# A change to a kernel

A Trainium2 kernel in raw Bass. Each change is traced through the code before it is run; then its result is given, and at the end why.

## The kernel

This version passes the check below. Parts that the changes do not touch are left out, as marked.

~~~python
from contextlib import ExitStack
import concourse.bass as bass
from concourse import mybir
F32 = mybir.dt.float32
F32R = mybir.dt.float32r
I32 = mybir.dt.int32
I16 = mybir.dt.int16
ALU = mybir.AluOpType
ACT = mybir.ActivationFunctionType
AX_X = mybir.AxisListType.X
P = 128
EPS = 1e-5
class Pos:
    def __init__(self, k, i=None, step=0):
        self.k, self.i, self.step = k, i, step
    def __add__(self, n):
        return Pos(self.k + n, self.i, self.step)
    def times(self, a, b=0):
        c = a * self.k + b
        return c if self.i is None else self.i * (a * self.step) + c
    def div(self, n):
        assert self.step % n == 0
        return Pos(self.k // n, self.i, self.step // n)
    def mod(self, n):
        assert self.step % n == 0
        return self.k % n
def wait(eng, sem, value):
    if not isinstance(value, int) or value > 0:
        eng.wait_ge(sem, value)
def gnn_moe_kernel(nc, x, src, dst, etype, basis, att, gate_w, root, bias,
                   moe_gate_wT, moe_gate_b, w1T, sb1, rb1, w2T, sb2, rb2, out):
    N, H = x.shape
# ... lines 33 to 39 left out
    NT = N // P + 1
    TAIL = N - P
    NG = NT // 2
    assert N % P and NT == 2 * NG + 1 and NT % 8 == 7
    PW = 2 * P
    NPAIR = (E + R * (PW - 1)) // PW
    ET = 2 * NPAIR
    assert NPAIR % 2 == 1
    ER, EC = 125, E // 125
    ISUB = 120 // NB
    BP = NB * ISUB
# ... lines 51 to 63 stand in the diff
    src_rows = nc.dram_tensor("src_rows", (ET, P), I16, kind="Internal").ap()
    w_dram = [nc.dram_tensor(f"w_dram{l}", (R * ISUB, P, H), F32, kind="Internal").ap() for l in range(2)]
    ctx = ExitStack()
    with ctx:
        base = nc.sbuf_base + (-nc.sbuf_base) % 64
        top = [base]
        def place(name, shape, dt=F32, at=None):
# ... lines 71 to 73 left out
            if at is None:
# ... lines 75 to 80 left out
        ones_lower = sb("ones_lower", [P, PW])
        ones, lower = ones_lower[:, 0:P], ones_lower[:, P:PW]
        before = sb("before", [P, P])
        gatew = [sb(f"gatew{l}", [P, R, H]) for l in range(2)]
        bias_b = [sb(f"bias_b{l}", [P, H]) for l in range(2)]
# ... lines 86 to 89 left out
        dst_slot = sb("dst_slot", [P, ET], I32)
        src_slot = sb("src_slot", [P, ET])
        src_row16 = sb("src_row16", [ET, P], I16)
        scat_slot = sb("scat_slot", [P, ET], I32)
        dups = sb("dups", [P, ET])
        trash_f = sb("trash_f", [P, ET])
        keep = sb("keep", [P, ET])
# ... lines 97 to 120 left out
        fill_rec = sb("fill_rec", [P, ET, 2], I32)
        zeros = sb("zeros", [P, H])
# ... lines 123 to 142 left out
        assert a6 <= a4 and e3 <= a3 <= e4
        late = max(e4, a4)
        top[0] = late
# ... lines 146 to 149 left out
        row_src = sb("row_src", [P, ET * P], I16)
        stage0, s1 = place("stage0", [P, KC, H], at=m_at)
        assert s1 <= top[0]
        xy_at = top[0]
        xin = sb("xin", [P, 4, 2, H])
        yout = sb("yout", [P, 2, 2, H])
        stage_w1, s3 = place("stage_w1", [P, KC, FH], at=xy_at)
        stage_w2, s4 = place("stage_w2", [P, FC, H], at=s3)
        assert s4 <= top[0]
# ... lines 159 to 162 left out
        xn_e = sb("xn_e", [P, 4, H])
        eh, el = sb("eh", [P, 2, H], F32R), sb("el", [P, 2, H], F32R)
        same = sb("same", [P, 2, 2, PW], F32R)
        msg = sb("msg", [P, 4, H])
        stage1, s2 = place("stage1", [P, KC, H], at=xe_at)
        assert s2 <= top[0]
        scratch = sb("scratch", [P, H])
        assert top[0] <= nc.sbuf_usable_end, (top[0], nc.sbuf_usable_end)
        th, tl = (th_a, th_b), (tl_a, tl_b)
        top[0] = late
        xr = sb("xr", [P, 2, QT, H])
        assert top[0] <= root2_end
# ... lines 175 to 194 left out
        pr = sb("pr", [P, QT, NE])
# ... lines 196 to 201 left out
        assert top[0] <= nc.sbuf_usable_end, (top[0], nc.sbuf_usable_end)
        bank = [ctx.enter_context(nc.psum_tensor(f"bank{i}", [P, 512], F32)) for i in range(8)]
        tpb, outb, wb, cnt = bank[0:2], bank[2:4], bank[4:6], bank[6]
        downb = [*wb, *tpb]
        def sem(name):
            return ctx.enter_context(nc.semaphore(name))
# ... lines 208 to 213 left out
        s_zero_rows = sem("trash_rows_zeroed")
# ... lines 215 to 231 left out
        s_norm = sem("tile_normalised")
        s_tp = sem("transposed")
        s_hi = sem("hi_written")
        s_lo = sem("lo_written")
        s_mm = sem("product_done")
# ... lines 237 to 242 stand in the diff
        s_gate = sem("gate_logit")
        s_sig = sem("gate_value")
        s_eh = sem("gated_hi")
        s_el = sem("gated_lo")
        s_scat = [sem(f"scattered{j}") for j in range(2)]
# ... lines 248 to 256 left out
        s_rs = sem("pair_rstd")
# ... lines 258 to 293 left out
        s_dn = sem("down_done")
        s_oe = sem("out_written")
        s_ost = [sem(f"out_stored{i}") for i in range(4)]
        def wait_apart(eng, sem, value):
            wait(eng, sem, value)
# ... lines 299 to 312 stand in the diff
                self.layer = LAYER[phase]
                self.T = t + START[phase]
                self.n = t + NODES_BEFORE[phase]
                self.g = t.div(2)
                self.gg = t.div(2) + (NG + 1) * self.layer
        class Pair:
            def __init__(self, phase, u):
                self.phase, self.u = phase, u
                self.layer = LAYER[phase]
                self.T = START[phase] + 2 * u
                self.U = PAIRS_BEFORE[phase] + u
                self.e = 2 * self.U
                self.two = 2 * (self.U % 2)
                self.own = 1 - u % 2
        def scattered(eng, layer):
            for j in range(2):
                eng.wait_ge(s_scat[j], 16 * NPAIR * (layer + 1))
        def pair_at(phase, u):
            return Pair(phase, u) if 0 <= u < NPAIR else None
        def later(st, ahead):
            if st.t.i is not None:
                return Step(st.phase, st.t + ahead)
# ... lines 335 to 342 stand in the diff
            for t in range(8):
                step(Step(phase, Pos(t)))
# ... lines 345 to 352 stand in the diff
            return st.t.div(2) + CS * st.layer
        def pair_rows(table, g, tiles):
            if tiles == 1:
                return table[TAIL:N, :].rearrange("(p j) d -> p j d", j=1)
            pairs = table[0:2 * P * NG, :].rearrange("(g p j) d -> g p j d", p=P, j=2)
# ... lines 358 to 363 stand in the diff
            for q in range(4):
                group(Pos(q))
            with eng.Fori(1, NQ // 4 - 1) as i:
                for k in range(4):
                    group(Pos(k, i, 4))
            for q in range(NQ - 4, NQ):
                group(Pos(q))
        def tiles_of(q):
            return QLAST if q.i is None and q.k == NQ - 1 else QT
        def missing(q):
            return q.i is None and q.k >= NQ
        block = ctx.enter_context(nc.Block())
        @block.sync
        def _(sp):
            def load_pair(phase, g):
                gg = g + (NG + 1) * LAYER[phase]
                tiles = 1 if g.i is None and g.k == NG else 2
                table = x if phase == SA else y1
                sp.dma_start(xin[:, gg.mod(4), 0:tiles, :], pair_rows(table, g, tiles)).then_inc(s_xin[gg.mod(4)], 16)
            def load_basis(layer, c):
                rows = basis[layer].rearrange("b (s i) o -> (b s) i o", s=ISUB)
                sl = slice(4 * c.k, 4 * c.k + 4) if c.i is None else bass.ds(c.times(4), 4)
                cg = c + CS * layer
                for q in (slice(0, BMAIN), slice(BMAIN, BP)):
                    sp.dma_start(basis_t[q, cg.mod(2), :, :], rows[q, sl, :]).then_inc(s_bin[cg.mod(2)], 16)
            def store_w(layer, u):
                ug = u + CS // 2 * layer
                wait(sp, s_wv, ug.times(2, 2))
                rows = w_dram[layer].rearrange("m (u c j) o -> u j m c o", c=2, j=4)
                for j in range(4):
                    if u.i is None:
                        dst_rows = rows[u.k, j]
                    else:
                        dst_rows = rows[bass.ds(u.times(1), 1), j].rearrange("u m c o -> m (u c) o")
                    sp.dma_start(dst_rows, wevac[32 * j:32 * j + R * ISUB, ug.mod(2), :, :]).then_inc(s_wst[ug.mod(2)], 16)
# ... lines 399 to 411 stand in the diff
                        else:
                            wait(sp, s_tp, st.T.times(1, 2))
                        load_pair(st.phase, st.g + 4)
                    if (st.t.i is not None or st.t.k > 1):
                        store_pair(st.phase, st.g + (-1))
                if c is not None:
                    if st.t.i is not None or st.t.k < 2 * CS - 4:
                        wait(sp, s_w, c.times(1, 1))
                        load_basis(st.layer, st.t.div(2) + 2)
                    if st.t.mod(4) == 3:
                        store_w(st.layer, st.t.div(4))
                if st.t.i is None and st.t.k in (2 * CS - 3, 2 * CS + 1):
                    first, last = (0, EARLY) if st.t.k < 2 * CS else (EARLY, CS)
                    for i in range(2):
                        sp.wait_ge(s_wst[i], 64 * (CS // 4 * st.layer + last // 4))
                    if st.layer:
                        sp.wait_ge(s_mm, C0)
                    rows = slice(4 * first, 4 * last)
                    sp.dma_start(wrl[rows, :, :].bitcast(F32),
                                 w_dram[st.layer].rearrange("m i o -> i m o")[rows]).then_inc(s_wl, 16)
            def store_pair(phase, g):
                gg = g + (NG + 1) * LAYER[phase]
                tiles = 1 if g.i is None and g.k == NG else 2
                n = g.times(2, tiles + NODES_BEFORE[phase])
# ... lines 436 to 451 stand in the diff
                sp.dma_start(t[:], a.rearrange("(p c) -> p c", p=ER)).then_inc(s_edges, 16)
            load_pair(SA, Pos(0))
            sp.dma_start(stage0[:], root[0].rearrange("(k p) o -> p k o", p=P)).then_inc(s_root[0], 16)
            for l in range(2):
                sp.dma_start(bias_b[l][:], bias[l].rearrange("(a d) -> a d", a=1).to_broadcast([P, H])).then_inc(s_small, 16)
                for s in range(R):
                    sp.dma_start(gatew[l][:, s, :], gate_w[l][s].rearrange("d a -> a d").to_broadcast([P, H])).then_inc(s_small, 16)
            for g in range(1, 4):
                load_pair(SA, Pos(g))
            for c in range(2):
                load_basis(0, Pos(c))
# ... lines 463 to 471 stand in the diff
            for c in range(1, FC):
                sp.dma_start(b1[:, c:c + 1], rb1[2 * c - 2:2 * c, :].rearrange("e (f a) -> (e f) a", a=1)).then_inc(s_sm2, 16)
            for i in range(3):
                sp.dma_start(b2[i * NR2:i * NR2 + NE, :], rb2).then_inc(s_sm2, 16)
                sp.dma_start(b2[i * NR2 + NE:(i + 1) * NR2, :], sb2).then_inc(s_sm2, 16)
            walk(sp, SA, step)
            flush_stores(SA)
            for c in range(2):
                load_basis(1, Pos(c))
            walk(sp, SC, step)
            flush_stores(SC)
            load_experts()
            def q_rows(table, q):
                if q.i is None and q.k == NQ - 1:
                    return table[N - QLAST * P:N, :].rearrange("(p j) d -> p j d", j=QLAST)
                groups = table[0:QT * P * (NQ - 1), :].rearrange("(q p j) d -> q p j d", p=P, j=QT)
                if q.i is None:
                    return groups[q.k]
                return groups[bass.ds(q.times(1), 1)].rearrange("q p j d -> p (q j) d")
            def q_tiles(q):
                return QLAST if q.i is None and q.k == NQ - 1 else QT
            def load_group(q):
                if q.i is None and q.k >= NQ:
# ... lines 495 to 497 left out
            def load_z(q):
                n = q_tiles(q)
                wait(sp, s_ost[q.mod(4)], q.div(4).times(16))
# ... lines 501 to 517 left out
            def group(q):
                if q.i is not None or q.k > 0:
# ... lines 520 to 526 left out
        def _(pool):
            pool.memset(ident[:], 0.0).then_inc(s_pool, 1)
            pool.memset(ones[:], 1.0).then_inc(s_pool, 1)
            pool.memset(zeros[:], 0.0).then_inc(s_pool, 1)
# ... lines 531 to 570 left out
            def rstd_of(r, m, mean, var, key, index, done):
                n = r.shape[-1]
                pool.tensor_scalar(r, var, EPS, None, ALU.add).then_inc(key, 1)
# ... lines 574 to 579 left out
            def pair_rstd(g):
                s, n = g.mod(4), 1 if g.i is None and g.k == NG else 2
                wait_apart(pool, s_ag, g.times(2, n))
                rstd_of(rstd[:, s, 0:n], nmr[:, s, 0:n], mv[:, s, 0:n, 0], mv[:, s, 0:n, 1], s_rs,
                        g, s_stat)
            for g in range(4):
                pair_rstd(Pos(g))
# ... lines 587 to 589 left out
            for g in range(4, pairs_done):
                pair_rstd(Pos(g))
# ... lines 592 to 595 left out
            pair_rstd(Pos(pairs_done))
# ... lines 597 to 599 left out
            pair_rstd(Pos(pairs_done + 1))
# ... lines 601 to 603 left out
            turn_g = TURN_AT // 2 + 3
            for g in range(pairs_done + 2, turn_g):
                pair_rstd(Pos(g))
            pool.wait_ge(s_row16, 1)
            pool.dma_start(src_rows, src_row16[:]).then_inc(s_srow, 16)
            pair_rstd(Pos(turn_g))
# ... lines 610 to 612 left out
            pool.dma_start(row_src[:],
                           src_rows.rearrange("(a t) p -> a (t p)", a=1).to_broadcast([P, ET * P])).then_inc(s_srcb, 16)
            def gather(pr):
                for e, t in ((pr.e, 2 * pr.u), (pr.e + 1, 2 * pr.u + 1)):
                    wait(pool, s_xn, e - 5)
                    pool.indirect_dma_start(out=gx[:, e % 6, :], out_offset=None, in_=x if pr.phase == SB else y1,
                                            in_offset=bass.IndirectOffsetOnAxis(ap=dst_slot[:, t:t + 1], axis=0))\
                        .then_inc(s_gx[e % 6], 16)
            def scatter(pr):
# ... lines 622 to 630 stand in the diff
                    pool.wait_ge(s_msg, e + 1)
                    pool.indirect_dma_start(out=y1 if pr.phase == SB else z,
                                            out_offset=bass.IndirectOffsetOnAxis(ap=scat_slot[:, t:t + 1], axis=0),
                                            in_=msg[:, e % 4, :], in_offset=None, compute_op=ALU.add)\
                        .then_inc(s_scat[e % 2], 16)
# ... lines 636 to 639 left out
            def ahead(phase, u):
                a4, a5 = pair_at(phase, u + 4), pair_at(phase, u + 5)
                if a5 and a5.u > 2:
                    gather(a5)
                if phase == SB and a4:
                    edge_root(a4)
            def edges(phase):
                for u in range(NPAIR):
                    if u:
# ... lines 649 to 664 stand in the diff
                ahead(SD, u)
            edges(SD)
            scattered(pool, 1)
            def group(q):
                if not missing(q + 3):
# ... lines 670 to 677 left out
            def add_x(q):
                n = tiles_of(q)
                wait(pool, s_zin[q.mod(4)], q.div(4).times(16, 16))
                wait(pool, s_xr[q.mod(2)], q.div(2).times(16, 16))
                zq = zr[:, q.mod(4), 0:n, :]
                pool.tensor_tensor(zq, zq, xr[:, q.mod(2), 0:n, :], ALU.add).then_inc(s_zx, 1)
# ... lines 684 to 688 left out
            walk_groups(pool, group)
        @block.scalar
        def _(act):
            act.wait_ge(s_root[0], 16)
            act.activation(root1h[:], stage0[:], ACT.Copy).then_inc(s_rooth, 1)
# ... lines 694 to 700 stand in the diff
                wait(act, s_tp, st.T.times(1, 1))
                wait(act, s_mm, st.T.times(1, -1))
                s = st.T.mod(2)
                f = ACT.Relu if st.phase == SC else ACT.Copy
                act.activation(th_a[:, s, :], tpb[s][:], f).then_inc(s_hi, 1)
            def edge_hi(pr):
                for b in range(2):
                    wait(act, s_tp, pr.T + b + 1)
                    wait(act, s_mm, pr.T - 2)
                    act.activation(th[pr.own][:, b, :], tpb[(pr.T + b) % 2][:], ACT.Copy).then_inc(s_hi, 1)
            def edge_xn(pr):
                for e in (pr.e, pr.e + 1):
                    s = e % 4
                    wait(act, s_el, e - 3)
                    if pr.phase == SB:
                        wait(act, s_est, pr.U + 1)
                        act.activation(xn_e[:, s, :], gx[:, e % 6, :], ACT.Identity, bias=enmr[:, s, :],
# ... lines 718 to 723 stand in the diff
                wait(act, s_gate, pr.e + 2)
                act.activation(gate[:, s:s + 2], logit[:, s:s + 2], ACT.Sigmoid).then_inc(s_sig, 1)
                wait(act, s_sig, pr.U + 1)
                if pr.u:
                    wait(act, s_tp, pr.T)
                for j in range(2):
                    act.activation(eh[:, j, :], xn_e[:, s + j, :], ACT.Copy, scale=gate[:, s + j:s + j + 1]).then_inc(s_eh, 1)
            def message(pr, j):
                e = pr.e + j
                wait(act, s_mm, pr.T + j + 1)
                wait(act, s_scat[j], 16 * (pr.U - 1))
                act.activation(msg[:, e % 4, :], outb[(pr.T + j) % 2][:], ACT.Copy).then_inc(s_msg, 1)
            def w_evac(c):
                u = c.div(2)
                wait(act, s_w, c.times(1, 1))
                if c.mod(2) == 0:
                    wait(act, s_wst[u.mod(2)], u.div(2).times(64))
                act.activation(wevac[:, u.mod(2), c.mod(2), :], wb[c.mod(2)][:], ACT.Copy).then_inc(s_wv, 1)
            def w_hi(layer, m):
                act.wait_ge(s_wl, 32 * (layer + 1))
# ... lines 744 to 752 left out
            def pair_step(phase, u):
                a1, a2, a3 = (pair_at(phase, u + n) for n in (1, 2, 3))
                if u > 0:
                    message(Pair(phase, u - 1), 1)
# ... lines 757 to 762 left out
                if u >= 0:
                    message(Pair(phase, u), 0)
                if phase == SD and u >= NPAIR - 5:
                    n = 2 * (u - (NPAIR - 5))
                    expert_hi(n)
                    expert_hi(n + 1)
            def step(st):
                a1, a2 = later(st, 1), later(st, 2)
                lead = lead_in(st)
                if a1:
# ... lines 773 to 778 stand in the diff
                if st.t.i is None:
                    if st.phase == SA and st.t.k == 1:
                        act.wait_ge(s_root[1], 16)
                        act.activation(root2h[:], stage1[:], ACT.Copy).then_inc(s_rooth, 1)
                    if W_SPLIT_AT <= st.t.k < W_SPLIT_AT + R * ISUB // 2:
                        for m in range(2):
                            w_hi(st.layer, 2 * (st.t.k - W_SPLIT_AT) + m)
                if lead:
                    pair_step(*lead)
            norm(Step(SA, Pos(0)))
            norm(Step(SA, Pos(1)))
            hi(Step(SA, Pos(0)))
# ... lines 791 to 797 stand in the diff
                pair_step(SD, u)
            message(Pair(SD, NPAIR - 1), 1)
            scattered(act, 1)
            def q_norm(q):
                n = tiles_of(q)
# ... lines 803 to 814 left out
            def gelu(q, c):
# ... lines 816 to 819 left out
                act.activation(gel[:, u % 2, 0:n], outb[u % 2][:, 0:n], ACT.Gelu,
# ... lines 821 to 869 left out
        def _(pe):
            def product(out_ap, hi_t, lo_t, hi_m, lo_m, ks, start=True, stop=True):
                ks = list(ks)
                for k in ks:
                    for a, b in ((hi_t, hi_m), (lo_t, hi_m), (hi_t, lo_m)):
                        first = start and k == ks[0] and a is hi_t and b is hi_m
                        last = stop and k == ks[-1] and b is lo_m
                        ins = pe.matmul(out_ap, a(k), b(k), start=first, stop=last)
                return ins
            pe.wait_ge(s_const, 1)
            pe.wait_ge(s_cnt, 1)
            pe.matmul(cnt[0:ER, 0:1], before[0:ER, 0:ER], e_scan[:, EC - 1:EC], start=True, stop=True)
            pe.matmul(cnt[:, 1:2], ones[0:ER, :], e_scan[:, EC - 1:EC], start=True, stop=True).then_inc(s_cnt, 1)
# ... lines 883 to 889 stand in the diff
                    if st.t.mod(2) == 0:
                        wait(pe, s_xin[st.gg.mod(4)], st.gg.div(4).times(16, 16))
                    source = xin[:, st.gg.mod(4), st.t.mod(2), :]
                for k in range(KC):
                    ins = pe.transpose(tpb[s][:, k * P:(k + 1) * P], source[:, k * P:(k + 1) * P], ident[:])
                ins.then_inc(s_tp, 1)
            def edge_turn(pr):
                wait(pe, s_same, 2 * pr.U + 2)
                wait(pe, s_el, pr.e + 2)
                for b in range(2):
                    wait(pe, s_lo, pr.T + b - 1)
                    for k in (2 * b, 2 * b + 1):
                        o = tpb[(pr.T + b) % 2][:, (k % 2) * PW:(k % 2 + 1) * PW]
                        for j in range(2):
                            m = same[:, pr.U % 2, j, :]
                            pe.matmul(o, eh[:, j, k * P:(k + 1) * P], m, start=j == 0, stop=False)
                            ins = pe.matmul(o, el[:, j, k * P:(k + 1) * P], m, start=False, stop=j == 1)
                    ins.then_inc(s_tp, 1)
# ... lines 908 to 915 stand in the diff
                product(outb[s][:], lambda k: th_a[:, s, k * P:(k + 1) * P], lambda k: tl_a[:, s, k * P:(k + 1) * P],
                        lambda k: rh[:, k, :], lambda k: rl[:, k, :], range(KC)).then_inc(s_mm, 1)
            def edge_multiply(pr):
                wait(pe, s_lo, pr.T + 2)
                r = pe.value_load(rel[0:1, pr.u:pr.u + 1], min_val=0, max_val=R - 1)
                def w(t):
                    return lambda k: t[:, bass.ds(r * ISUB + k, 1), :].rearrange("p m o -> p (m o)")
                for j in range(2):
# ... lines 924 to 930 stand in the diff
            def w_rows(c, layer):
                wait(pe, s_bin[c.mod(2)], c.div(2).times(32, 32))
                wait(pe, s_wv, c.times(1, -1))
                for j in range(4):
                    ins = pe.matmul(wb[c.mod(2)][32 * j:32 * j + 32, :], att_block[layer][:], basis_t[:, c.mod(2), j, :],
                                    start=True, stop=True, tile_position=(0, 32 * j))
                ins.then_inc(s_w, 1)
            def step(st):
                a1 = later(st, 1)
                lead = lead_in(st)
                if st.phase == SA and st.t.i is None and st.t.k == TURN_AT:
                    pe.wait_ge(s_slots, 2)
                    pe.transpose(bank[7][0:ET, 0:P], src_slot[:], ident[:]).then_inc(s_turned, 1)
                if a1:
                    transpose(a1)
                if lead and lead[1] == -1:
                    edge_turn(Pair(lead[0], 0))
                if st.t.i is None and st.t.k == 0:
                    pe.wait_ge(s_rootl, st.layer + 1)
                multiply(st)
                c = w_step(st)
                if c is not None:
                    w_rows(c, st.layer)
            def pair_step(phase, u):
                a1 = pair_at(phase, u + 1)
                if a1:
                    edge_turn(a1)
                if u == 0:
                    pe.wait_ge(s_wlo, R * ISUB * (LAYER[phase] + 1))
                edge_multiply(Pair(phase, u))
            transpose(Step(SA, Pos(0)))
# ... lines 962 to 967 stand in the diff
                pair_step(SD, u)
            scattered(pe, 1)
            pe.wait_ge(s_ewl, 2 * FC)
            pe.wait_ge(s_qs, 1)
            def q_transpose(q, k):
# ... lines 973 to 981 left out
            def up(q, c):
# ... lines 983 to 988 left out
                product(outb[u % 2][:, 0:n], lambda k: w1h[:, k, c * P:(c + 1) * P], lambda k: w1l[:, k, c * P:(c + 1) * P],
# ... lines 990 to 1027 left out
            def group(q):
                nxt = q + 1
                for c in range(FC):
                    if q.i is not None or q.k or c > 1:
# ... lines 1032 to 1053 left out
        def _(dve):
# ... lines 1055 to 1062 left out
            dve.tensor_tensor_scan(e_scan[:], ones[0:ER, 0:EC], e_zero[:], 0.0, ALU.mult, ALU.add).then_inc(s_cnt, 1)
# ... lines 1064 to 1069 left out
            link(dve.tensor_scalar(n_col[:, 1:2], n_col[:, 0:1], PW - 1, None, ALU.add))
# ... lines 1071 to 1073 left out
            link(dve.tensor_scalar(n_colf[:, 3:4], n_colf[:, 2:3], float(PW), None, ALU.mult))
            link(dve.tensor_tensor(e_f[:, 0, :], e_scan[:], e_zero[:], ALU.subtract))
            link(dve.tensor_scalar(e_f[:, 0, :], e_f[:, 0, :], n_colf[0:ER, 0:1], None, ALU.add))
            link(dve.tensor_tensor(e_f[:, 1, :], e_iota[:], e_f[:, 0, :], ALU.subtract))
            link(dve.tensor_scalar(e_f[:, 1, :], e_f[:, 1, :], n_colf[0:ER, 3:4], None, ALU.add))
            link(dve.tensor_tensor(e_f[:, 2, :], e_f[:, 0, :], e_f[:, 1, :], ALU.subtract))
            link(dve.tensor_tensor(e_f[:, 2, :], e_f[:, 2, :], e_zero[:], ALU.mult))
            link(dve.tensor_tensor(e_i[:, 0, :], e_f[:, 2, :], e_f[:, 1, :], ALU.add))
            dve.tensor_scalar(e_i[:, 1, :], e_i[:, 0, :], P - 1, None, ALU.bitwise_and)
            link(dve.tensor_scalar(e_i[:, 2, :], e_i[:, 0, :], 7, None, ALU.logical_shift_right))
            dve.scalar_tensor_tensor(out=e_pos[:], in0=e_i[:, 1, :], scalar=float(ET), in1=e_i[:, 2, :],
                                     op0=ALU.mult, op1=ALU.add).then_inc(s_pos, 1)
            dve.wait_ge(s_recl, 16 * 2 * R)
            link(dve.tensor_reduce(sub_mask[:], ident[0:BP, 0:BP].rearrange("p (b s) -> p s b", s=ISUB), AX_X, ALU.add))
# ... lines 1088 to 1093 left out
            def pair_stats(st):
                par, j = st.gg.mod(4), st.t.mod(2)
                n = 1 if is_tail(st) else 2
                if j == 0:
                    wait(dve, s_xin[par], st.gg.div(4).times(16, 16))
                dve.bn_stats(bn[:, par, j, :], xin[:, par, j, :]).then_inc(s_bn, 1)
                if j == n - 1:
                    wait_apart(dve, s_bn, st.n.times(1, 1))
                    for i in range(n):
                        dve.bn_aggr(mv[:, par, i, :], bn[:, par, i, :]).then_inc(s_ag, 1)
            def lo(st):
                wait(dve, s_hi, st.T.times(1, 1))
                s = st.T.mod(2)
                if st.phase == SC:
                    ins = dve.scalar_tensor_tensor(out=tl_a[:, s, :], in0=tpb[s][:], scalar=0.0, in1=th_a[:, s, :].bitcast(F32),
                                                   op0=ALU.max, op1=ALU.subtract)
                else:
                    ins = dve.tensor_tensor(tl_a[:, s, :], tpb[s][:], th_a[:, s, :].bitcast(F32), ALU.subtract)
                ins.then_inc(s_lo, 1)
            def edge_turned_lo(pr):
                for b in range(2):
                    wait(dve, s_hi, pr.T + b + 1)
                    dve.tensor_tensor(tl[pr.own][:, b, :], tpb[(pr.T + b) % 2][:], th[pr.own][:, b, :].bitcast(F32),
                                      ALU.subtract).then_inc(s_lo, 1)
# ... lines 1118 to 1128 stand in the diff
                    wait(dve, s_gx[e % 6], 16 * (e // 6 + 1))
                    wait(dve, s_xn, e - 3)
                    dve.bn_stats(ebn[:, s, :], gx[:, e % 6, :]).then_inc(s_ebn, 1)
                for e in (pr.e, pr.e + 1):
                    dve.wait_ge(s_ebn, e + 1)
# ... lines 1134 to 1136 left out
                dve.tensor_scalar(erstd[:, s, 0], emv[:, s, 1], EPS, None, ALU.add).then_inc(s_ers, 1)
# ... lines 1138 to 1142 left out
            def edge_gate(pr):
                r = dve.value_load(rel[0:1, pr.u:pr.u + 1], min_val=0, max_val=R - 1)
                for e in (pr.e, pr.e + 1):
# ... lines 1146 to 1148 left out
                    dve.scalar_tensor_tensor(out=scratch[:], in0=xn_e[:, s, :], scalar=1.0,
                                             in1=gatew[pr.layer][:, bass.ds(r, 1), :].rearrange("p r d -> p (r d)"),
                                             op0=ALU.mult, op1=ALU.mult, accum_out=logit[:, s:s + 1]).then_inc(s_gate, 1)
            def edge_lo(pr):
                for j in range(2):
                    s = pr.two + j
                    dve.wait_ge(s_eh, pr.e + j + 1)
                    dve.scalar_tensor_tensor(out=el[:, j, :], in0=xn_e[:, s, :], scalar=gate[:, s:s + 1],
                                             in1=eh[:, j, :].bitcast(F32), op0=ALU.mult, op1=ALU.subtract).then_inc(s_el, 1)
            def edge_same(pr):
                if pr.U > 1:
                    dve.wait_ge(s_tp, pr.T - 2 if pr.u > 1 else (pr.u + 1) * 2 + B0 + ET - 4)
                rows = row_src[:, pr.u * PW:(pr.u + 1) * PW]
# ... lines 1162 to 1165 left out
            def w_lo(layer, m):
                dve.wait_ge(s_wh, R * ISUB * layer + m + 1)
# ... lines 1168 to 1178 left out
            def find_repeats(first, count):
                for t in range(first, first + count):
                    first_row, masked = (t // 2 * PW, ones_lower[:, 0:PW]) if t % 2 else (t * P, lower[:])
# ... lines 1182 to 1186 left out
            def scatter_rows():
                dve.wait_ge(s_dup, ET)
# ... lines 1189 to 1191 left out
                dve.tensor_tensor(scat_slot[:], dups[:], trash_f[:], ALU.add).then_inc(s_sidx, 1)
            def pair_step(phase, u):
                a1, a2, a3, a4 = (pair_at(phase, u + n) for n in (1, 2, 3, 4))
                if a2:
                    edge_same(a2)
                if a3 and phase == SB:
                    edge_shift(a3)
# ... lines 1199 to 1205 stand in the diff
                    edge_gate(a3)
                if a4 and phase == SB:
                    edge_stats(a4)
                if phase == SD and u >= NPAIR - 5:
                    expert_lo(u - (NPAIR - 5))
            def step(st):
                a1, a4, b1_ = (later(st, n) for n in (1, 4, -1))
                lead = lead_in(st)
                if a1:
                    lo(a1)
                if b1_:
# ... lines 1217 to 1222 stand in the diff
                        dve.tensor_tensor(root2l[:], stage1[:], root2h[:].bitcast(F32), ALU.subtract).then_inc(s_rootl, 1)
                    if st.phase == SA and st.t.k == TURN_AT + 1:
                        dve.wait_ge(s_turned, 1)
                        dve.tensor_copy(src_row16[:], bank[7][0:ET, 0:P]).then_inc(s_row16, 1)
                    if st.phase == SA and st.t.k == REPEATS_AT:
                        dve.wait_ge(s_srcb, 16)
                    if st.phase == SA and REPEATS_AT <= st.t.k < REPEATS_AT + ET // 3:
                        find_repeats(3 * (st.t.k - REPEATS_AT), 3)
                    if st.phase == SA and st.t.k == REPEATS_AT + ET // 3:
                        scatter_rows()
                    if W_SPLIT_AT <= st.t.k < W_SPLIT_AT + R * ISUB // 2:
                        for m in range(2):
                            w_lo(st.layer, 2 * (st.t.k - W_SPLIT_AT) + m)
                if lead:
                    pair_step(*lead)
            for t in range(2):
                pair_stats(Step(SA, Pos(t)))
            dve.wait_ge(s_rooth, 1)
            dve.tensor_tensor(root1l[:], stage0[:], root1h[:].bitcast(F32), ALU.subtract).then_inc(s_rootl, 1)
            for t in range(2, 4):
                pair_stats(Step(SA, Pos(t)))
            lo(Step(SA, Pos(0)))
# ... lines 1245 to 1250 stand in the diff
                pair_step(SD, u)
            dve.wait_ge(s_mm, D0 + ET)
            for n in range(FC, 2 * FC):
                expert_lo(n)
            dve.wait_ge(s_sm2, 16 * (2 + FC + 6))
# ... lines 1256 to 1258 left out
            dve.scalar_tensor_tensor(out=b2r[:], in0=b2lo[:], scalar=lo_row[:, 0:1], in1=b2r[:].bitcast(F32),
                                     op0=ALU.mult, op1=ALU.add).then_inc(s_chain, 1)
# ... lines 1261 to 1264 left out
            for k in range(KC):
                dve.tensor_copy(gwp[:, k, :], zeros[:, 0:P])
            for i in range(2):
                ins = dve.tensor_copy(cwt[:, i, :], zeros[:])
# ... lines 1269 to 1309 left out
            def route_a(q, chain):
# ... lines 1311 to 1313 left out
                chain(dve.tensor_reduce(lgs[:, 0:n, :], parts, AX_X, ALU.add))
                chain(dve.tensor_tensor(lg[:, 0:n, :], lgs[:, 0:n, :],
                                        gbias[:].rearrange("p (a e) -> p a e", a=1).to_broadcast([P, n, NE]), ALU.add))
# ... lines 1317 to 1321 left out
            def route_b(q, chain):
                n = tiles_of(q)
                wait(dve, s_ex, q.times(1, 1))
                chain(dve.tensor_reduce(sm[:, 0:n], ex[:, 0:n, :], AX_X, ALU.add))
# ... lines 1326 to 1342 left out
            def q_out(q, j):
                wait(dve, s_dn, q.times(QT, j + 1))
                zt = zr[:, q.mod(4), j, :]
                dve.tensor_tensor(zt, downb[j][:], zt, ALU.add).then_inc(s_oe, 1)
# ... lines 1347 to 1369 left out
            for j in range(QT):
                ins = dve.tensor_tensor(zr[:, 0, j, :], zr[:, 0, j, :], xr[:, 0, j, :], ALU.add)
# ... lines 1372 to 1380 left out
def kernel(**inputs):
# ... lines 1382 to 1391 left out
    laid["gate_wT"] = f["ffn_gate_w"].T
    laid["w1T"] = _np.concatenate([f["ffn_sw1"].reshape(-1, d), f["ffn_rw1"].reshape(-1, d)]).T
# ... lines 1394 to 1408 left out
~~~

## The check

Each version is built for the chip and then run in the instruction-level simulator with its race detector on. The run must end, and the outputs must be finite and agree with the reference within bounds. A version can fail by a data race, a semaphore race, a deadlock, NaN or inf, wrong values, a read of memory that it has not written, or a refusal by the build. The simulator fills memory that was never written with NaN and refuses most reads of bytes that still belong to an earlier tile.

## Change 1, to the kernel above

~~~diff
--- before.py
+++ after.py
@@ -51,13 +51,17 @@
     BMAIN = BP // 16 * 16
     CS = P // 4
     EARLY = 28
-    TURN_AT, REPEATS_AT, W_SPLIT_AT = 48, 56, 68
+    TURN_AT, REPEATS_AT, W_SPLIT_AT = 48, 55, 68
     TRASH = N
     NQ = N // (4 * P) + 1
     QT = 4
     QLAST = 3
-    A0, B0, C0, D0 = 0, NT, NT + ET, 2 * NT + ET
-    SA, SB, SC, SD = "A", "B", "C", "D"
+    LATE = 5
+    NA = NT - LATE
+    assert NA % 2 == 0 and LATE < 8
+    A0, B0, L0, C0, D0 = 0, NA, NA + ET, NT + ET, 2 * NT + ET
+    SA, SB, SL, SC, SD = "A", "B", "late A", "C", "D"
+    NSTORE = [16 * ((NA // 2 + 1) // 2), 16 * (NA // 4)]
     y1 = nc.dram_tensor("y1", (N + PW, H), F32, kind="Internal").ap()
     z = nc.dram_tensor("z", (N + PW, H), F32, kind="Internal").ap()
     records = nc.dram_tensor("records", (P * ET, 2), I32, kind="Internal").ap()
@@ -237,6 +241,7 @@
         s_y = sem("y_written")
         s_msg = sem("message_written")
         s_ystore = [sem(f"y_stored{i}") for i in range(2)]
+        s_late = sem("late_rows_added")
         s_gx = [sem(f"gathered{i}") for i in range(6)]
         s_est = sem("edge_stats_known")
         s_xn = sem("edge_rows_normalised")
@@ -299,14 +304,19 @@
             if not isinstance(value, int):
                 eng.sem_inc(s_apart[0 if eng.engine == mybir.EngineType.DVE else 1], 1)
         def phase_of(S):
-            for name, first, count in ((SA, A0, NT), (SC, C0, NT)):
-                if first <= S < first + count:
-                    return name, S - first
+            for name, t0, t1 in ((SA, 0, NA), (SL, NA, NT), (SC, 0, NT)):
+                if START[name] + t0 <= S < START[name] + t1:
+                    return name, S - START[name]
             return None, 0
-        START = {SA: A0, SB: B0, SC: C0, SD: D0}
-        NODES_BEFORE = {SA: 0, SC: NT}
+        START = {SA: A0, SB: B0, SL: L0 - NA, SC: C0, SD: D0}
+        NODES_BEFORE = {SA: 0, SL: 0, SC: NT}
         PAIRS_BEFORE = {SB: 0, SD: NPAIR}
-        LAYER = {SA: 0, SB: 0, SC: 1, SD: 1}
+        LAYER = {SA: 0, SB: 0, SL: 0, SC: 1, SD: 1}
+        LAST = {SA: NA - 1, SC: NT - 1}
+        def stored(i, layer):
+            return NSTORE[i] + 16 * (NG + 1) // 2 * layer
+        def buffer_free(i, gg):
+            return gg.div(2).times(16, NSTORE[i] - 16 * (NG + 1) // 2 if gg.k > NG else 0)
         class Step:
             def __init__(self, phase, t):
                 self.phase, self.t = phase, t
@@ -335,8 +345,9 @@
             name, k = phase_of(st.T.k + ahead)
             return Step(name, Pos(k)) if name == st.phase else None
         def lead_in(st):
-            if st.t.i is None and st.t.k >= NT - 9 and (NT - 1 - st.t.k) % 2 == 0:
-                return (SB if st.phase == SA else SD), -1 - (NT - 1 - st.t.k) // 2
+            left = LAST[st.phase] - st.t.k if st.t.i is None and st.phase in LAST else -1
+            if 0 <= left < 9 and left % 2 == 0:
+                return (SB if st.phase == SA else SD), -1 - left // 2
             return None
         def walk(eng, phase, step):
             stop = 2 * CS - 16
@@ -345,8 +356,11 @@
             with eng.Fori(1, stop // 8) as i:
                 for k in range(8):
                     step(Step(phase, Pos(k, i, 8)))
-            for t in range(stop, NT):
+            for t in range(stop, LAST[phase] + 1):
                 step(Step(phase, Pos(t)))
+        zero_rows = [(y1, r) for r in range(NA * P, N + PW, P)] + [(z, r) for r in range(N, N + PW, P)]
+        zero_stores = len(zero_rows)
+        LATE_DMAS = (LATE + 1) // 2
         def w_step(st):
             if st.t.mod(2) == 0 or (st.t.i is None and st.t.k >= 2 * CS):
                 return None
@@ -358,6 +372,7 @@
             if g.i is None:
                 return pairs[g.k]
             return pairs[bass.ds(g.times(1), 1)].rearrange("g p j d -> p (g j) d")
+        late_steps = [Step(SL, Pos(t)) for t in range(NA, NT)]
         def is_tail(st):
             return st.t.i is None and st.t.k == NT - 1
         def walk_groups(eng, group):
@@ -399,13 +414,15 @@
             def step(st):
                 if st.phase == SC and st.t.i is None and st.t.k == 0:
                     scattered(sp, 0)
-                    sp.wait_ge(s_norm, NT)
                     for g in range(4):
+                        sp.wait_ge(s_norm, min(NT, NT + 1 - 2 * (4 - g)))
                         load_pair(SC, Pos(g))
                 j = st.t.mod(2)
                 c = w_step(st)
                 if j == 0:
                     more = st.t.i is not None or st.g.k + 4 <= NG
+                    if st.phase == SC and st.t.i is None and st.g.k + 4 == NA // 2:
+                        sp.wait_ge(s_late, 16 * LATE_DMAS)
                     if more:
                         if st.phase == SA:
                             wait(sp, s_norm, st.n.times(1, 2))
@@ -436,16 +453,15 @@
                 wait(sp, s_y, n)
                 if tiles == 1:
                     before_gg = gg + (-1)
-                    sp.wait_ge(s_ystore[before_gg.mod(2)], 16 * (before_gg.k // 2 + 1))
+                    sp.wait_ge(s_ystore[before_gg.mod(2)], buffer_free(before_gg.mod(2), before_gg) + 16)
                 table = y1 if phase == SA else z
                 sp.dma_start(pair_rows(table, g, tiles), yout[:, gg.mod(2), 0:tiles, :]).then_inc(s_ystore[gg.mod(2)], 16)
             def flush_stores(phase):
-                for g in range(NG, NG + 1):
-                    store_pair(phase, Pos(g))
+                store_pair(phase, Pos(LAST[phase] // 2))
             def load_experts():
                 sp.wait_ge(s_mm, D0)
-                sp.wait_ge(s_ystore[0], 16 * (NG + 1))
-                sp.wait_ge(s_ystore[1], 16 * (NG + 1))
+                for i in range(2):
+                    sp.wait_ge(s_ystore[i], stored(i, 1))
                 sp.dma_start(stage_w1[:], w1T.rearrange("(k p) f -> p k f", p=P)).then_inc(s_stw, 16)
                 sp.dma_start(stage_w2[:], w2T.rearrange("(c p) d -> p c d", p=P)).then_inc(s_stw, 16)
             for t, a in ((e_type, etype), (e_src, src), (e_dst, dst)):
@@ -463,9 +479,9 @@
             sp.dma_start(stage1[:], root[1].rearrange("(k p) o -> p k o", p=P)).then_inc(s_root[1], 16)
             sp.wait_ge(s_const, 1)
             sp.dma_start(records.rearrange("(p t) c -> p t c", p=P), fill_rec[:]).then_inc(s_fill, 16)
-            for table in (y1, z):
-                for i in range(2):
-                    sp.dma_start(table[N + i * P:N + (i + 1) * P, :], zeros[:]).then_inc(s_zero_rows, 16)
+            for table, r in zero_rows:
+                n = min(P, N + PW - r)
+                sp.dma_start(table[r:r + n, :], zeros[0:n, :]).then_inc(s_zero_rows, 16)
             sp.dma_start(gw[:], moe_gate_wT.rearrange("(k p) e -> p k e", p=P)).then_inc(s_sm2, 16)
             sp.dma_start(gbias[:], moe_gate_b.rearrange("(a e) -> a e", a=1).to_broadcast([P, NE])).then_inc(s_sm2, 16)
             sp.dma_start(b1[:, 0:1], sb1.rearrange("n (f a) -> (n f) a", a=1)).then_inc(s_sm2, 16)
@@ -622,9 +638,9 @@
                 if pr.u == 0:
                     if pr.phase == SB:
                         pool.wait_ge(s_sidx, 1)
-                        pool.wait_ge(s_zero_rows, 64)
+                        pool.wait_ge(s_zero_rows, 16 * zero_stores)
                     for i in range(2):
-                        pool.wait_ge(s_ystore[i], 16 * (NG + 1) // 2 * (pr.layer + 1))
+                        pool.wait_ge(s_ystore[i], stored(i, pr.layer))
                 for j in range(2):
                     wait(pool, s_scat[j], 16 * pr.U)
                 for e, t in ((pr.e, 2 * pr.u), (pr.e + 1, 2 * pr.u + 1)):
@@ -649,16 +665,25 @@
                         scatter(Pair(phase, u - 1))
                     ahead(phase, u)
                 scatter(Pair(phase, NPAIR - 1))
-            for g in range(turn_g + 1, NG - 1):
+            for g in range(turn_g + 1, NA // 2 - 1):
                 pair_rstd(Pos(g))
-            for u in range(3):
-                gather(Pair(SB, u))
-            for g in range(NG - 1, NG + 1):
-                pair_rstd(Pos(g))
+                if g == NA // 2 - 5:
+                    for u in range(3):
+                        gather(Pair(SB, u))
             for u in range(-4, 0):
                 ahead(SB, u)
+                if NA // 2 + u + 3 < NG:
+                    pair_rstd(Pos(NA // 2 + u + 3))
+            pair_rstd(Pos(NG))
             edges(SB)
             scattered(pool, 0)
+            for g in range(NA // 2, NG):
+                pool.wait_ge(s_y, 2 * g + 2)
+                pool.dma_start(pair_rows(y1, Pos(g), 2), yout[:, g % 2, :, :], accum_op=ALU.add).then_inc(s_late, 16)
+            pool.wait_ge(s_y, NT)
+            again = P - N % P
+            pool.dma_start(y1[TAIL + again:N, :], xn_e[again:P, 0, :], accum_op=ALU.add).then_inc(s_late, 16)
+            pool.wait_ge(s_late, 16 * LATE_DMAS)
             for u in range(3):
                 gather(Pair(SD, u))
             for u in range(-4, 0):
@@ -694,7 +719,10 @@
             def norm(st):
                 par, j = st.gg.mod(4), st.t.mod(2)
                 wait(act, s_stat, st.gg.times(1, 1))
-                wait(act, s_tp, st.T.times(1, -1))
+                if st.phase == SL and st.t.k < NA + 2:
+                    wait(act, s_tp, st.t.k - 1)
+                else:
+                    wait(act, s_tp, st.T.times(1, -1))
                 act.activation(xn_a[:, st.t.mod(2), :], xin[:, par, j, :], ACT.Identity,
                                bias=nmr[:, par, j:j + 1], scale=rstd[:, par, j:j + 1]).then_inc(s_norm, 1)
             def hi(st):
@@ -718,6 +746,8 @@
                                        scale=erstd[:, s, :]).then_inc(s_xn, 1)
                     else:
                         wait(act, s_gx[e % 6], 16 * (e // 6 + 1))
+                        if pr.u == 0:
+                            act.wait_ge(s_late, 16 * LATE_DMAS)
                         act.activation(xn_e[:, s, :], gx[:, e % 6, :], ACT.Relu).then_inc(s_xn, 1)
             def edge_gated(pr):
                 s = pr.two
@@ -773,6 +803,8 @@
                     hi(a1)
                 if a2 and st.phase == SA:
                     norm(a2)
+                elif st.phase == SA:
+                    norm(Step(SL, st.t + 2))
                 c = w_step(st)
                 if c is not None:
                     w_evac(c)
@@ -791,7 +823,13 @@
             walk(act, SA, step)
             for u in range(NPAIR):
                 pair_step(SB, u)
+            hi(late_steps[0])
             message(Pair(SB, NPAIR - 1), 1)
+            for st in late_steps:
+                if not is_tail(st):
+                    hi(Step(SL, st.t + 1))
+                if st.t.k + 2 < NT:
+                    norm(Step(SL, st.t + 2))
             hi(Step(SC, Pos(0)))
             walk(act, SC, step)
             for u in range(NPAIR):
@@ -883,7 +921,7 @@
             def transpose(st):
                 s = st.T.mod(2)
                 wait(pe, s_lo, st.T.times(1, -1))
-                if st.phase == SA:
+                if st.layer == 0:
                     wait(pe, s_norm, st.n.times(1, 1))
                     source = xn_a[:, st.t.mod(2), :]
                 else:
@@ -908,8 +946,8 @@
             def multiply(st):
                 s = st.T.mod(2)
                 wait(pe, s_lo, st.T.times(1, 1))
-                if st.phase == SC and st.t.i is None and st.t.k < 2:
-                    pe.wait_ge(s_msg, ET - 1 + st.t.k)
+                if st.phase == SL and st.t.k < NA + 2:
+                    pe.wait_ge(s_msg, ET - 1 + st.t.k - NA)
                 else:
                     wait(pe, s_y, st.n.times(1, -1))
                 rh, rl = (root1h, root1l) if st.layer == 0 else (root2h, root2l)
@@ -924,7 +962,7 @@
                     if pr.u:
                         pe.wait_ge(s_msg, pr.e + j - 1)
                     else:
-                        pe.wait_ge(s_y, NT * (pr.layer + 1) - 1 + j)
+                        pe.wait_ge(s_y, (NT + NT if pr.layer else NA) - 1 + j)
                     def turned(t):
                         return lambda k: t[pr.own][:, k // 2, (k % 2) * PW + j * P:(k % 2) * PW + (j + 1) * P]
                     product(outb[(pr.T + j) % 2][:], turned(th), turned(tl), w(wrh), w(wrl), range(KC)).then_inc(s_mm, 1)
@@ -962,6 +1000,11 @@
             walk(pe, SA, step)
             for u in range(NPAIR):
                 pair_step(SB, u)
+            transpose(late_steps[0])
+            for st in late_steps:
+                if not is_tail(st):
+                    transpose(Step(SL, st.t + 1))
+                multiply(st)
             transpose(Step(SC, Pos(0)))
             walk(pe, SC, step)
             for u in range(NPAIR):
@@ -1118,11 +1161,13 @@
             def y_out(st):
                 wait(dve, s_mm, st.T.times(1, 1))
                 if st.t.mod(2) == 0:
-                    wait(dve, s_ystore[st.gg.mod(2)], st.gg.div(2).times(16))
+                    wait(dve, s_ystore[st.gg.mod(2)], buffer_free(st.gg.mod(2), st.gg))
                 if st.t.i is None and st.t.k == 0 and st.phase == SA:
                     dve.wait_ge(s_small, 16 * 2 * (R + 1))
-                dve.tensor_tensor(yout[:, st.gg.mod(2), st.t.mod(2), :], outb[st.T.mod(2)][:], bias_b[st.layer][:],
-                                  ALU.add).then_inc(s_y, 1)
+                if st.t.i is None and st.t.k in (0, 2) and st.phase == SC:
+                    dve.wait_ge(s_late, 16 * LATE_DMAS)
+                target = xn_e[:, 0, :] if st.phase == SL and is_tail(st) else yout[:, st.gg.mod(2), st.t.mod(2), :]
+                dve.tensor_tensor(target, outb[st.T.mod(2)][:], bias_b[st.layer][:], ALU.add).then_inc(s_y, 1)
             def edge_stats(pr):
                 for e in (pr.e, pr.e + 1):
                     s = e % 4
@@ -1199,7 +1244,8 @@
                 if a1:
                     edge_turned_lo(a1)
                 if u == 0:
-                    y_out(Step(SA if phase == SB else SC, Pos(NT - 1)))
+                    nodes = SA if phase == SB else SC
+                    y_out(Step(nodes, Pos(LAST[nodes])))
                 if a2:
                     edge_lo(a2)
                 if a3:
@@ -1217,6 +1263,10 @@
                     y_out(b1_)
                 if a4 and st.phase == SA:
                     pair_stats(a4)
+                elif st.phase == SA:
+                    pair_stats(Step(SL, st.t + 4))
+                    if st.t.k + 1 == NA:
+                        pair_stats(late_steps[-1])
                 if st.t.i is None:
                     if st.phase == SA and st.t.k == 1:
                         dve.wait_ge(s_rooth, 2)
@@ -1245,6 +1295,11 @@
             walk(dve, SA, step)
             for u in range(NPAIR):
                 pair_step(SB, u)
+            lo(late_steps[0])
+            for st in late_steps:
+                if not is_tail(st):
+                    lo(Step(SL, st.t + 1))
+                y_out(st)
             lo(Step(SC, Pos(0)))
             walk(dve, SC, step)
             for u in range(NPAIR):
~~~

### Trace

1. Hunks in order.
- Constants: REPEATS_AT 56→55, NA = NT-5, phase SL ("late A") placed after the edges B, NSTORE.
- New semaphore s_late.
- phase_of, START, LAST, stored, buffer_free.
- lead_in and walk end at LAST; list of zero rows; late_steps.
- SP, SC step 0: one wait on s_norm per pair instead of one wait for NT; wait on s_late before y1 pair NA/2.
- store_pair, flush, load_experts: new s_ystore totals; zero stores widened.
- Pool: scatter waits, order of pair_rstd and gather, accumulating DMAs from yout and xn_e into y1.
- ACT: norm/hi for SL, s_late before the D edges.
- PE: transpose/multiply for SL, s_y and s_msg waits.
- DVE: y_out target and waits, pair_stats for late tiles, lo/y_out loop.

2. Numbers. N is not printed. The assert gives NT = 8m+7, so NG = 4m+3 and NG+1 is a multiple of 4. TURN_AT and the splits suggest NT = 79: NG = 39, NA = 74, pairs 0..36 early, pairs 37, 38 and tail pair 39 late. The walk ends at t = 73. W_SPLIT_AT + R*ISUB//2 must not pass 74, and REPEATS_AT + ET//3 must be at most 73. The values of R and ET are not printed, so this stays undecided. The shift by one of REPEATS_AT fits ET = 54.

3. Does each yout buffer get the right store count? Early pairs 0..36 give 19 even and 18 odd stores: NSTORE = [304, 288]. Late gg = 37 waits 18*16 = 288 on semaphore 1; gg = 38 waits 19*16 = 304 on semaphore 0. For C, gg = 40 waits 320+304-320 = 304, gg = 41 waits 320+288-320 = 288, and t = 0 and t = 2 also wait for s_late, which frees yout from the accumulating DMAs. The counts agree.

4. Can the Pool order stall? The range 28..35 runs first, with gathers for pairs 0..2 at g = 32. Then ahead(-4), rstd 36, ahead(-3), rstd 37, ahead(-2), rstd 38, ahead(-1), rstd 39. rstd 37 needs statistics of tiles 74, 75, made in DVE steps 70, 71; rstd 38 needs tile 77, made in step 73. ACT norm(SL 74) in step 72 needs s_stat 38, which is rstd 37. gather(3) needs s_xn 2, which comes from the lead-in edges. Those ACT lines are partly left out, but no printed cycle appears.

5. Late PE/ACT/DVE slots. START[SL] = L0-NA, so tile 74 has T = L0, directly after the edges' T. norm(74) waits s_tp ≥ 73, meaning tile 72 has left xn_a slot 0. norm(75) waits 74, tile 73 out of slot 1. norm(76) waits T-1 = L0+75-NA = L0+1 transposes, so tile 74 is transposed. Multiply of 74 and 75 waits s_msg ET-1 and ET before reusing outb; edge pair 0 waits s_y 73 and 74. These hold.

6. Late rows in y1. Zero stores start at row NA*P = 9472, in steps of P, with the last one short at n = min(P, N+PW-r). Pool waits for all of them before the first scatter. The late adds come after scattered(pool, 0), so no two accumulates of the same bytes overlap; the Trainium skill's DMA page says an accumulate reads its destination and writes it later with nothing holding the bytes. The tail adds only partitions again..P-1, that is N%P rows not covered by earlier tiles. Pair 38 and the tail write disjoint rows. SP waits s_late before loading C pair 37, the first one with late rows, and Pool waits for s_late before the D gathers. This part is ordered.

7. xn_e[:, 0, :] as the tail target: its last edge reader is edge_lo on DVE and eh on ACT, and edge_lo waits s_eh. The D edge_xn waits s_late at u == 0, after the DMA has read the slot. Legal SBUF source for a GpSimd-issued accumulate.

8. Now the xin loads of phase C. Removed: `sp.wait_ge(s_norm, NT)`. Added: `sp.wait_ge(s_norm, min(NT, NT + 1 - 2 * (4 - g)))`. load_pair uses gg = g + NG+1, so with NG+1 a multiple of 4 the slots are 0..3. Their previous tenants are layer-0 pairs NG-3..NG, i.e. 36, 37, 38, 39: tiles 72-73, 74-75, 76-77, 78. Counts needed for their last norm: 74, 76, 78, 79. Counts waited for: 72, 74, 76, 78. Each is short, by 2, 2, 2 and 1.

9. Does something else close the gap? `scattered(sp, 0)` comes first. The last B scatter follows ACT's `message(Pair(SB, NPAIR - 1), 1)`. ACT normalised tiles 72..75 in the SA walk, before the edges, so slots 0 and 1 are covered by that chain. For slot 2, norm(76) is issued in the late loop at st = 74 and norm(77) at st = 75, both after that last message. Scatter completion therefore says nothing about them. The wait for 76 is already satisfied by norms 0..75.

10. Are there other waits on that path? load_pair has none, only the dma_start. Before it SP ran flush_stores(SA), which waits for s_y up to tile 73, and load_basis(1). The wait for 76 and s_scat are all that precede the load into xin[:, 2, 0:2, :]. ACT reads `xin[:, par, j, :]` with par = 38 % 4 = 2 in norm(76) and norm(77). That is a DMA write against an ACT read of the same SBUF bytes with no ordering.

11. Slot 3 likewise: SP waits 78, meaning norm(77), while norm(78) still reads xin[:, 3, 0, :] for the tail tile. ACT issues norm(78) after hi(77), which waits for PE. SP can issue the load of pair 3 at once. This is a second unordered pair. The cap min(NT, ...) can never bind at 2*(4-g), a sign that the counts sit one pair too low.

12. Weighing. Stores, buffer counts, late accumulates and PSUM slots close on printed lines. The hidden values of R and ET could leave a split step outside the walk, but nothing printed shows it. The unmet order is certain in structure: C's load of pair 2 overwrites xin slot 2 without waiting for the norms of tiles NT-3 and NT-2, and pair 3's load without waiting for the tail norm. Wrong values could follow on some timings, but the race detector should report the unordered accesses first. The forecast is a data race on xin.

Verdict before the run: it fails with a data race (chance of passing: 4 in 100).

### Result

The version failed with a data race.

~~~text
RaceCondition: Single-core race (core 0)
WRITE(xin_118) without proper synchronization with prior op READ(xin_118) which is Activation instruction #384, but this WRITE is only synchronized with Activation instructions through #382. The current op is SDMA packets on HWDGE queue of SP (qSPDynamicHW) engines 0,1,2,3,4,5,6,7,8,9,10,11,12,13,14,15 (#247 on engine 0).
Prior Instruction I-3329 : ACT Activation wait:S[transposed]>=117 out=[dt.float32@xn_a_122_set:[[1024, 128], [1, 512]]] in=[dt.float32@xin_118_set+2048:[[4096, 128], [1, 512]], dt.float32@nmr_71_set+4:[[8, 128], [1, 1]], dt.float32@rstd_70_set+4:[[8, 128], [1, 1]], 0] func=ActivationFunctionType.Identity  update:S[tile_normalised]++1
Current Instruction I-535 :  SP DMACopy wait:S[tile_normalised]>=76 out=[dt.float32@xin_118_set+2048:[[4096, 128], [1, 1024]]] in=[dt.float32@y1_set+262144:[[1024, 128], [1, 1024]]] queue=qSPDynamicHW mode=Copy oob_is_err=True cce_op=AluOpType.bypass single_packet=False ant_dge_precooked=True  update:S[tile_pair_loaded2]+=16
~~~

## Trying a fix

Steps 8 and 10 found this: the message's WRITE at offset 2048 is the load of pair 2 behind `tile_normalised` >= 76; the READ, waiting for 117 transposes, is `norm` of tile 76. Each wait must count its own slot's last pair: `3 - g`, not `4 - g`.

~~~diff
--- before.py
+++ after.py
@@ -416,5 +416,5 @@
                     scattered(sp, 0)
                     for g in range(4):
-                        sp.wait_ge(s_norm, min(NT, NT + 1 - 2 * (4 - g)))
+                        sp.wait_ge(s_norm, min(NT, NT + 1 - 2 * (3 - g)))
                         load_pair(SC, Pos(g))
                 j = st.t.mod(2)
~~~

The four waits become 74, 76, 78 and 79, the counts after the last norms of pairs 36 to 39, so every slot of `xin` is free before its load; `min` now binds for the tail. The late norms need no load of phase C, so the longer waits should close no cycle. The remaining risk is a second fault in the late accumulates or in left-out lines, which the early stop could have hidden; the printed counts for `s_ystore` and `s_late` agree. Chance of passing: 87 in 100.

The patched version deadlocked.

~~~text
DeadlockException: Deadlock detected!
simulate(): machine quiescent with 9 timeline(s) still parked — deadlock:
  Core 0: DVE waits for SP, SP waits for PE, PE waits for DVE.
  The program has branches, so an instruction said to be still to come may never run.
  Core 0: DVE is stuck at I-14863 (TensorTensor, kernel.py:1170): y_stored1 (Sem137) is 288 and must be >= 304. SP I-558 (DMACopy, kernel.py:458) would add 16, but comes 11 instructions after I-541, where SP is stuck; 11 more instructions would add to it.
  Core 0: SP is stuck at I-541 (DMACopy, kernel.py:403): w_rows_formed (Sem155) is 32 and must be >= 33. PE I-7924 (Matmult, kernel.py:973) would add 1, but comes 35 instructions after I-7886, where PE is stuck; 15 more instructions would add to it.
[cut]
~~~

### A second try, on top of the first

The first fault is gone: SP has passed its loads of phase C. A stall it hid now shows. DVE waits in `y_out` for `y_stored1` >= 304. For the late tail, tile 78, gg is 39, so `buffer_free` gives 19*16 = 304. Slot 1 has only the 18 early stores, 288; pair 37 goes out by Pool and counts on `s_late`. The change sent the tail to `xn_e` but left the `yout` wait standing; step 3 checked gg 37 and 38 only. DVE so never reaches `lo` of phase C; PE likely stops in its first `multiply`, and SP waits for a 33rd `s_w`. The tail writes no `yout`, so it needs no such wait. Phase C's tail writes `yout` and must keep it.

~~~diff
--- before.py
+++ after.py
@@ -1161,5 +1161,5 @@
             def y_out(st):
                 wait(dve, s_mm, st.T.times(1, 1))
-                if st.t.mod(2) == 0:
+                if st.t.mod(2) == 0 and not (st.phase == SL and is_tail(st)):
                     wait(dve, s_ystore[st.gg.mod(2)], buffer_free(st.gg.mod(2), st.gg))
                 if st.t.i is None and st.t.k == 0 and st.phase == SA:
~~~

The tail then waits only for its product, and `s_y` reaches NT, which frees Pool's last late add and DVE's `lo` for phase C. Slot 0 of `xn_e` is free by then: `edge_lo` has waited for `s_eh`, so ACT's reads are done, and PE has waited for `s_el` in `edge_turn` before the product that `y_out` waits for, so DVE's own reads are done too. Later counts hold: gg 41 asks for 288, gg 43 for 304 after one store. What remains is a race or wrong values in the late accumulates, which no run has yet reached. Chance of passing: 84 in 100.

The patched version passed the check.

The run confirms both mends together; nothing was run on a chip. The patch cures both faults, adds no order beyond what each slot's last reader needs, and gives up no part of the change. Three remarks need correcting. The first try's "the printed counts for `s_ystore` and `s_late` agree" was false: the late tail's wait asks for 304 where only 288 can come. "step 3 checked gg 37 and 38 only": it also counted gg = 40 and 41. "which no run has yet reached": `s_y` had reached 78, so nothing printed held back the adds of pairs 37 and 38.

## Why change 1 failed

The rule is the code's: a buffer may be reloaded only after its last read, here ordered by that reader's increment or by a chain of waits that follows the read. The old kernel's `sp.wait_ge(s_norm, NT)` covered all four slots. After the change `scattered(sp, 0)` still covers slots 0 and 1, but not tile 76 and later. On a chip nothing orders the DMA write after the ACT read, so tile 76 can be normalised from new bytes (not run).

The deadlock has its own rule: a wait may count only increments that can come before it has passed. The stores of phase C do add to `y_stored1`, but they come behind this wait. A tile that does not write `yout` also needs no wait for `yout` to be free. Before the change the tail was a `yout` tile, and every earlier pair was stored on `s_ystore`, so the count was reached.

The trace in hindsight. The forecast of a data race on `xin` was right. Steps 8 to 10 decided it.

Step 3, "The counts agree": false. It tested gg = 37, 38, 40 and 41 but left out the late tail, gg = 39, whose wait could never be met; the second run deadlocked there. Step 12, "Stores, buffer counts ... close on printed lines", repeats the slip for the buffer counts.

Step 2, "fits ET = 54", was a guess. The first message's wait for 117 equals NA + ET + 1, so ET = 42, and REPEATS_AT + ET//3 = 69, inside the walk. NT = 79, also guessed there, is confirmed by the wait at 76. The slot 3 race of step 11 is real by the code, though not reported; the patched version's wait of 79 removes it.

To carry over. When one wait for a whole phase is split into a wait per buffer, compute for each slot the count after its last reader. When a phase is split so that the stores of some tiles no longer count on the old semaphore, recount each wait on it through the tail tile.
